# Rescheduling the remaining shared-expert work around routing and the first expert loads, with four residual buffers in the final stage and small schedule changes

A Trainium2 kernel in raw Bass, reviewed for correctness before it was run.

## The reference

~~~python
import numpy as np
import jax
import jax.numpy as jnp
def _softmax(x, axis=-1):
    return jax.nn.softmax(x, axis=axis)
def _gelu(x):
    return jax.nn.gelu(x, approximate=True)
def _silu(x):
    return jax.nn.silu(x)
def _sigmoid(x):
    return jax.nn.sigmoid(x)
def _layernorm(x, axis=-1, eps=1e-05):
    m = jnp.mean(x, axis=axis, keepdims=True)
    v = jnp.var(x, axis=axis, keepdims=True)
    return (x - m) / jnp.sqrt(v + eps)
def _scatter_add(tgt, idx, src, axis=0):
    return tgt.at[idx].add(src)
def _segment_sum(src, seg, n):
    return jax.ops.segment_sum(src, seg, n)
kernel_name = 'mk_sandwich_d1_jaxref_r4_d6cbc8'
def setup_inputs(seed: int=0):
    np.random.seed(seed)
    _w = jnp.asarray
    def _L0_attn_setup():
        import jax, jax.numpy as jnp
        import numpy as np
        B, T, D, N, R = (2, 512, 256, 16, 64)
        key = jax.random.key(seed)
        ks = jax.random.split(key, 8)
        sc = 0.02
        return {'x': jax.random.normal(ks[0], (B, T, D), jnp.float32), 'W_in': jax.random.normal(ks[1], (2 * D, D), jnp.float32) * sc, 'conv_w': jax.random.normal(ks[2], (D, 3), jnp.float32) * sc, 'W_x': jax.random.normal(ks[3], (R + 2 * N, D), jnp.float32) * sc, 'W_dt': jax.random.normal(ks[4], (D, R), jnp.float32) * sc, 'b_dt': jnp.ones((D,), jnp.float32), 'A_log': jnp.full((D, N), -2.0, jnp.float32), 'D_param': jnp.ones((D,), jnp.float32), 'W_C': jax.random.normal(ks[5], (D, N), jnp.float32) * sc, 'W_out': jax.random.normal(ks[6], (D, D), jnp.float32) * sc}
    _L0_attn_in = _L0_attn_setup()
    def _L0_ffn_setup():
        import jax, jax.numpy as jnp
        import numpy as np
        TOP_K = 2
        key = jax.random.key(seed)
        ks = jax.random.split(key, 6)
        B, S, H, F, E = (4, 512, 256, 1024, 8)
        x = jax.random.normal(ks[0], (B, S, H), dtype=jnp.float32)
        gate_w = jax.random.normal(ks[1], (E, H), dtype=jnp.float32) * 0.02
        W1 = jax.random.normal(ks[2], (E, H, F), dtype=jnp.float32) * (1.0 / np.sqrt(H))
        b1 = jnp.zeros((E, F), dtype=jnp.float32)
        W2 = jax.random.normal(ks[3], (E, F, H), dtype=jnp.float32) * (1.0 / np.sqrt(F))
        b2 = jnp.zeros((E, H), dtype=jnp.float32)
        sW1 = jax.random.normal(ks[4], (H, F), dtype=jnp.float32) * (1.0 / np.sqrt(H))
        sb1 = jnp.zeros((F,), dtype=jnp.float32)
        sW2 = jax.random.normal(ks[5], (F, H), dtype=jnp.float32) * (1.0 / np.sqrt(F))
        sb2 = jnp.zeros((H,), dtype=jnp.float32)
        return {'x': x, 'gate_w': gate_w, 'W1': W1, 'b1': b1, 'W2': W2, 'b2': b2, 'sW1': sW1, 'sb1': sb1, 'sW2': sW2, 'sb2': sb2}
    _L0_ffn_in = _L0_ffn_setup()
    _d = {'L0_attn_x': _L0_attn_in['x'], 'L0_attn_W_in': _L0_attn_in['W_in'], 'L0_attn_conv_w': _L0_attn_in['conv_w'], 'L0_attn_W_x': _L0_attn_in['W_x'], 'L0_attn_W_dt': _L0_attn_in['W_dt'], 'L0_attn_b_dt': _L0_attn_in['b_dt'], 'L0_attn_A_log': _L0_attn_in['A_log'], 'L0_attn_D_param': _L0_attn_in['D_param'], 'L0_attn_W_C': _L0_attn_in['W_C'], 'L0_attn_W_out': _L0_attn_in['W_out'], 'L0_ffn_gate_w': _L0_ffn_in['gate_w'], 'L0_ffn_W1': _L0_ffn_in['W1'], 'L0_ffn_b1': _L0_ffn_in['b1'], 'L0_ffn_W2': _L0_ffn_in['W2'], 'L0_ffn_b2': _L0_ffn_in['b2'], 'L0_ffn_sW1': _L0_ffn_in['sW1'], 'L0_ffn_sb1': _L0_ffn_in['sb1'], 'L0_ffn_sW2': _L0_ffn_in['sW2'], 'L0_ffn_sb2': _L0_ffn_in['sb2']}
    _x0 = _d['L0_attn_x']
    _d['L0_attn_x'] = jax.random.normal(jax.random.fold_in(jax.random.key(seed), 1), (4, 1024, 256), dtype=_x0.dtype)
    del _x0
    return _d
def reference(L0_attn_x, L0_attn_W_in, L0_attn_conv_w, L0_attn_W_x, L0_attn_W_dt, L0_attn_b_dt, L0_attn_A_log, L0_attn_D_param, L0_attn_W_C, L0_attn_W_out, L0_ffn_gate_w, L0_ffn_W1, L0_ffn_b1, L0_ffn_W2, L0_ffn_b2, L0_ffn_sW1, L0_ffn_sb1, L0_ffn_sW2, L0_ffn_sb2):
    def _L0_attn_ref(x, W_in, conv_w, W_x, W_dt, b_dt, A_log, D_param, W_C, W_out):
        import jax, jax.numpy as jnp
        import numpy as np
        B, T, D, N, R = (2, 512, 256, 16, 64)
        xz = jnp.einsum('btd,ed->bte', x, W_in)
        xc, z = jnp.split(xz, 2, axis=-1)
        xp = jnp.pad(xc, ((0, 0), (1, 1), (0, 0)))
        xconv = xp[:, :-2] * conv_w[:, 0] + xp[:, 1:-1] * conv_w[:, 1] + xp[:, 2:] * conv_w[:, 2]
        xs = jax.nn.silu(xconv)
        x_dbl = jnp.einsum('btd,ed->bte', xs, W_x)
        dt_param = x_dbl[..., :R]
        Bp = x_dbl[..., R:R + N]
        Cp = x_dbl[..., R + N:]
        dt = jax.nn.softplus(dt_param @ W_dt.T + b_dt) + 1e-05
        A_disc = jnp.exp(-jnp.exp(A_log)[None, None] * dt[..., None])
        Bx = Bp[:, :, None, :] * dt[..., None] * xs[..., None]
        C = Cp @ W_C.T
        def step(s, inp):
            A_t, Bx_t = inp
            s = A_t * s + Bx_t
            return (s, s.sum(-1))
        s0 = jnp.zeros((x.shape[0], D, N), x.dtype)
        _, ssum = jax.lax.scan(step, s0, (A_disc.transpose(1, 0, 2, 3), Bx.transpose(1, 0, 2, 3)))
        ssum = ssum.transpose(1, 0, 2)
        y = C * ssum + D_param * xs
        return jnp.einsum('btd,ed->bte', y, W_out) * jax.nn.silu(z)
    def _L0_ffn_ref(x, gate_w, W1, b1, W2, b2, sW1, sb1, sW2, sb2):
        import jax, jax.numpy as jnp
        import numpy as np
        TOP_K = 2
        B, S, H = x.shape
        E = gate_w.shape[0]
        x_flat = x.reshape(-1, H)
        logits = x_flat @ gate_w.T
        probs = jax.nn.softmax(logits.astype(jnp.float32), axis=-1)
        top_w, sel = jax.lax.top_k(probs, TOP_K)
        top_w = top_w / jnp.sum(top_w, axis=-1, keepdims=True)
        combine = jnp.sum(jax.nn.one_hot(sel, E, dtype=top_w.dtype) * top_w[..., None], axis=1)
        combine = combine.astype(x.dtype)
        h = jax.nn.gelu(jnp.einsum('th,ehf->tef', x_flat, W1) + b1[None], approximate=False)
        y = jnp.einsum('tef,efh->teh', h, W2) + b2[None]
        out = jnp.einsum('teh,te->th', y, combine)
        sh = jax.nn.gelu(x_flat @ sW1 + sb1, approximate=False)
        out = out + sh @ sW2 + sb2
        return out.reshape(B, S, H)
    x = L0_attn_x
    x = x + _layernorm(_L0_attn_ref(_layernorm(x, axis=-1), L0_attn_W_in, L0_attn_conv_w, L0_attn_W_x, L0_attn_W_dt, L0_attn_b_dt, L0_attn_A_log, L0_attn_D_param, L0_attn_W_C, L0_attn_W_out), axis=-1)
    x = x + _layernorm(_L0_ffn_ref(_layernorm(x, axis=-1), L0_ffn_gate_w, L0_ffn_W1, L0_ffn_b1, L0_ffn_W2, L0_ffn_b2, L0_ffn_sW1, L0_ffn_sb1, L0_ffn_sW2, L0_ffn_sb2), axis=-1)
    return x
_drawn_inputs = setup_inputs
def setup_inputs(seed=0):
    import zlib
    import numpy as np
    out = dict(_drawn_inputs(seed))
    spreads = {'L0_attn_b_dt': (1.0, 0.6),
     'L0_attn_A_log': (-2.0, 0.6),
     'L0_attn_D_param': (1.0, 0.2),
     'L0_ffn_b1': (0.0, 0.1),
     'L0_ffn_b2': (0.0, 0.1),
     'L0_ffn_sb1': (0.0, 0.1),
     'L0_ffn_sb2': (0.0, 0.1)}
    factors = {'L0_attn_W_x': 50.436, 'L0_attn_W_dt': 64.0, 'L0_attn_W_C': 47.309}
    for name, (base, spread) in spreads.items():
        noise = np.random.default_rng([zlib.crc32(name.encode()), seed]).standard_normal(out[name].shape)
        drawn = base * np.exp(spread * noise) if base else spread * noise
        out[name] = jnp.asarray(drawn.astype(out[name].dtype))
    for name, factor in factors.items():
        out[name] = (out[name] * factor).astype(out[name].dtype)
    return out
~~~

## The kernel before

This version passed the check below.

Parts that the change does not touch are left out, as marked.

~~~python
import concourse.bass as bass
from concourse import mybir
from contextlib import ExitStack
T, D, F, E, NB, TB = 4096, 256, 1024, 8, 4, 1024
NTOK = T // 128
ROWS = 256
NTILE = (2 * T + E * (ROWS - 1)) // ROWS
NCOL = NTILE * ROWS // 128
CI, CT, CO, CM8, CTH, CTI, CMH, CEP, CP, CR, CV = 0, 128, 256, 384, 392, 408, 448, 456, 457, 458, 586
CW = 650
class Queues:
    ENGINES = ("tensor", "vector", "scalar", "gpsimd", "sync")
    def __init__(self, sem):
        self.items = {e: [] for e in self.ENGINES}
        self.sems = {e: sem("s_" + e) for e in self.ENGINES}
        self.count = {e: 0 for e in self.ENGINES}
    def op(self, engine, fn, *after):
        self.count[engine] += 1
        self.items[engine].append((fn, after, self.sems[engine], 1))
        return (self.sems[engine], self.count[engine], engine)
    def bare(self, engine, fn, *after):
        self.items[engine].append((fn, after, None, 0))
    def dma(self, engine, lane, fn, *after):
        lane.count += 16
        self.items[engine].append((fn, after, lane.sem, 16))
# ... lines 26 to 39 left out
class Ring:
    def __init__(self, bufs):
        self.bufs, self.free, self.at = bufs, [() for _ in bufs], -1
        self.held = set()
    def take(self):
        assert len(self.held) < len(self.bufs)
        self.at = (self.at + 1) % len(self.bufs)
# ... lines 47 to 53 left out
def build(nc, x, W_inT, conv_w, W_xT, W_dtT, b_dt, A_log, D_param, W_CT, W_outT, gate_wT,
          W1, b1, W2, b2, sW1, sb1, sW2, sb2, cst, sel, out):
    f32, bf16, i32, u32 = mybir.dt.float32, mybir.dt.bfloat16, mybir.dt.int32, mybir.dt.uint32
    ALU, ACT, AX = mybir.AluOpType, mybir.ActivationFunctionType, mybir.AxisListType
    x1_d = nc.dram_tensor("x1_d", [T, D], f32, kind="Internal").ap()
    xn_d = nc.dram_tensor("xn_d", [T, D], f32, kind="Internal").ap()
    sh_d = nc.dram_tensor("sh_d", [T, D], f32, kind="Internal").ap()
    z_d = nc.dram_tensor("z_d", [2 * T, D], f32, kind="Internal").ap()
    ctx = ExitStack()
    with ctx:
        def sb(name, shape, dt=f32):
            return ctx.enter_context(nc.sbuf_tensor(name, shape, dt))
        def sem(name):
            return ctx.enter_context(nc.semaphore(name))
# ... lines 68 to 74 left out
        C = sb("C", [128, CW])
        SEL = sb("SEL", [96, 16], bf16)
# ... lines 77 to 95 left out
        texp = sb("texp", [128, NTILE], i32)
        idg = sb("idg", [128, NCOL], i32)
        ids = sb("ids", [128, NCOL], i32)
        stats2 = [sb(f"stats{i}", [128, 8, 6]) for i in range(2)]
        mv2 = [sb(f"mv{i}", [128, 8, 2]) for i in range(2)]
        rs2 = [sb(f"rs{i}", [128, 8]) for i in range(2)]
        nm2 = [sb(f"nm{i}", [128, 8]) for i in range(2)]
        ARENA = 45060
        arena = sb("arena", [128, ARENA])
        at = [0]
        def cut(n):
            at[0] += n
            assert at[0] <= ARENA, at[0]
            return arena[:, at[0] - n:at[0]]
        PSUM = ctx.enter_context(nc.psum_tensor("psum", [128, 8 * 512], f32))
        PS = [PSUM[:, 512 * i:512 * i + 512] for i in range(8)]
        def load(dst, src, name="w"):
            return dma("sync", lane(name), lambda e: e.dma_start(dst, src))
        def rows8(a):
            return a.rearrange("(j p) d -> p j d", p=128)
        ringN = Ring([cut(2048).rearrange("p (c t) -> p c t", c=2) for _ in range(2)])
        hT = cut(2048).rearrange("p (f t) -> p f t", f=8)
        ringO = Ring([cut(512).rearrange("p (j d) -> p j d", j=2) for _ in range(2)])
        kept = at[0]
        ringX1 = Ring([cut(512).rearrange("p (j d) -> p j d", j=2) for _ in range(2)])
        TA = cut(2052)
        TBb = cut(2048)
# ... lines 123 to 131 left out
        bst = [cut(512).bitcast(bf16) for _ in range(2)]
        ringA = Ring([cut(1024) for _ in range(4)])
        ringS = Ring([cut(1024) for _ in range(7)])
        PA, PB = cut(2048), cut(2048)
        yb = PA.rearrange("p (c t) -> p c t", c=2)
        gb = nb = PB.rearrange("p (j d) -> p j d", j=8)
        gen = Ring(PS[4:8])
        bbr = Ring([PSUM[:, 0:1024], PSUM[:, 1024:2048]])
        st = {"ln": 0, ("ln", 0): (), ("ln", 1): (), "TA": (), "TB": (), "PA": (), "PB": (), "hT": (), "u": [(), ()]}
        R = {}
        x_t = {}
        def load_x(b):
            for h in range(4):
                x_t[b, h] = dma("sync", lane(f"x{h}"), lambda e, h=h: e.dma_start(
                    xnb[:, 2 * h:2 * h + 2, :], rows8(x[b])[:, 2 * h:2 * h + 2, :]), *st["TA"])
        load_x(0)
        load(C[:, :], cst)
        load(cw[:, :, :], conv_w.rearrange("(c p) k -> p c k", p=128))
        t_c = load(wxz[:, :, :], W_inT.rearrange("(c p) e -> p c e", p=128))
        z_wx = op("gpsimd", lambda e: e.memset(wx[:, :, :], 0.0))
        wxv = W_xT.rearrange("(c p) e -> p c e", p=128)
        pieces = [(0, 0, 64), (64, 80, 16)] + [(80 + 32 * g, 64, 16) for g in range(3)]
        for to, fr, n in pieces:
            t_wx = dma("sync", lane("wx"), lambda e, to=to, fr=fr, n=n: e.dma_start(
                wx[:, :, to:to + n], wxv[:, :, fr:fr + n]), z_wx)
        load(wdc[0:64, :], W_dtT, "v")
# ... lines 158 to 163 left out
        t_v = load(wg[:, :, :], gate_wT.rearrange("(c p) e -> p c e", p=128), "v")
        load(s1[:, :, :], sW1.rearrange("(c p) f -> p c f", p=128), "s")
        load(s2[:, :, :], sW2.rearrange("(c p) h -> p c h", p=128), "s")
        load(sb1t[:, :], sb1, "s")
        t_s = load(sb2t[:, :], sb2.unsqueeze(0).to_broadcast([128, D]), "s")
        def exp_ln():
            q.bare("scalar", lambda e: e.preload_act_table_set("natural_log_exp_and_others"))
        exp_ln()
        t_ea = op("scalar", lambda e: e.activation(nea[:, :, :], nea[:, :, :], ACT.Exp), t_v)
        t_nea = op("vector", lambda e: e.tensor_scalar(
            nea[:, :, :], nea[:, :, :], -1.0, None, ALU.mult), t_ea)
        def layernorm(src, dst, w, *ready, free=()):
            u = st["ln"] = (st["ln"] + 1) % 2
            stats, mv, rs, nm = stats2[u], mv2[u], rs2[u], nm2[u]
            for j in range(8):
                t = op("vector", lambda e, j=j: e.bn_stats(stats[:, j, :], src(j)), *ready[j])
            for j in range(8):
                t = op("vector", lambda e, j=j: e.bn_aggr(mv[:, j, :], stats[:, j, :]), t, *st["ln", u])
            t = op("vector", lambda e: e.tensor_scalar(rs[:, :], mv[:, :, 1], eps, None, ALU.add), t)
            t = op("gpsimd", lambda e: e.tensor_tensor(rs[:, :], rs[:, :], mhalf, ALU.pow), t)
            yield
            t = op("vector", lambda e: e.scalar_tensor_tensor(
                nm[:, :], mv[:, :, 0], -1.0, rs[:, :], ALU.mult, ALU.mult), t)
            for j in range(8):
                w.append(op("scalar", lambda e, j=j: e.activation(
                    dst(j), src(j), ACT.Identity, bias=nm[:, j:j + 1], scale=rs[:, j:j + 1]), t, *free))
            st["ln", u] = (w[-1],)
            yield
            yield
        def transposed(src, dst, after, free, w):
# ... lines 194 to 198 left out
            for h in range(2):
                w.append([])
                for c in range(2):
                    i, ps, fr = gen.take()
                    for j in range(4):
                        t = op("tensor", lambda e, j=j, c=c, h=h, ps=ps: e.transpose(
                            ps[:, 128 * j:128 * j + 128], src(4 * h + j)[:, 128 * c:128 * c + 128],
                            ident), t_c, after[4 * h + j], *fr)
# ... lines 207 to 212 left out
        def prep_a(b):
            r = R[b] = {"xt": [], "a": []}
            w, xt, a = [], r["xt"], r["a"]
            yield from layernorm(lambda j: xnb[:, j, :], lambda j: xnb[:, j, :], w,
                                 *[(x_t[b, j // 2], t_c) for j in range(8)])
            yield from transposed(lambda j: xnb[:, j, :], xnT, w, st["TB"], xt)
            a += [op("gpsimd", lambda e: e.memset(xcp[:, :, 0:1], 0.0), xt[1][1]),
                  op("gpsimd", lambda e: e.memset(xcp[:, :, 1025:1026], 0.0), xt[1][1])]
            for c in range(2):
                for h in range(2):
                    i, ps, fr = gen.take()
                    for k in range(2):
                        t = op("tensor", lambda e, c=c, h=h, k=k, ps=ps: e.matmul(
                            ps, wxz[:, k, 128 * c:128 * c + 128],
                            xnT[:, k, 512 * h:512 * h + 512], start=k == 0, stop=k == 1), *xt[h], *fr)
                    t = op("scalar", lambda e, c=c, h=h, ps=ps: e.copy(
                        xcp[:, c, 1 + 512 * h:513 + 512 * h], ps), t, xt[1][1])
                    gen.give(i, t)
                    a.append(t)
                    yield
        def prep_b(b):
            p, r = b % 2, R[b]
            xt, a = r["xt"], r["a"]
            cv, txs = [], []
            def conv(c):
                t = op("vector", lambda e: e.tensor_scalar(
                    xs[p][:, c, :], xcp[:, c, 1:1025], cw[:, c, 1:2], None, ALU.mult), *a, *st.get(f"xs{p}", ()))
                t = op("vector", lambda e: e.scalar_tensor_tensor(
                    xs[p][:, c, :], xcp[:, c, 0:1024], cw[:, c, 0:1], xs[p][:, c, :], ALU.mult, ALU.add), t)
                cv.append(op("vector", lambda e: e.scalar_tensor_tensor(
                    xs[p][:, c, :], xcp[:, c, 2:1026], cw[:, c, 2:3], xs[p][:, c, :], ALU.mult, ALU.add), t))
            def gate():
                for g in range(4):
                    i, ps, fr = gen.take()
                    for j in range(2):
                        for k in range(2):
                            t = op("tensor", lambda e, g=g, j=j, k=k, ps=ps: e.matmul(
                                ps[:, 256 * j:256 * j + 256], xnT[:, k, 128 * (2 * g + j):128 * (2 * g + j) + 128],
                                wxz[:, k, 256:512], start=k == 0, stop=k == 1), *xt[1], *fr)
# ... lines 252 to 331 left out
        Y = []
# ... lines 333 to 354 left out
        AHEAD, YOUT = 3, 2
        def main(b):
# ... lines 357 to 377 left out
            for k in range(32):
# ... lines 379 to 395 left out
                if n == 0:
                    S0, i0, t_p = S, i_s, t_sc
                else:
                    t_p = op("gpsimd", lambda e, S=S, S0=S0: e.tensor_tensor(S0, S0, S, ALU.add), t_p, t_sc)
                    ringS.give(i_s, t_p)
                if n == 15:
# ... lines 402 to 407 left out
        def post(b):
            p, r = b % 2, R[b]
            gt = []
            def gated(g, i, ps, t):
                t = op("vector", lambda e: e.tensor_tensor(
                    gb[:, 2 * g:2 * g + 2, :], zsl[p][:, 2 * g:2 * g + 2, :],
                    ps.rearrange("p (j d) -> p j d", j=2), ALU.mult), t, r["zs"], *st["PB"])
                gen.give(i, t)
                gt.extend([t, t])
            held = None
            for g in range(4):
                i, ps, fr = gen.take()
                for j in range(2):
                    for k in range(2):
                        t = op("tensor", lambda e, g=g, j=j, k=k, ps=ps: e.matmul(
                            ps[:, 256 * j:256 * j + 256], yb[:, k, 128 * (2 * g + j):128 * (2 * g + j) + 128],
                            wout[:, k, :], start=k == 0, stop=k == 1), r["y"], *fr)
                st["PA"] = (t,)
                if held:
                    gated(*held)
                held = (g, i, ps, t)
                yield
            gated(*held)
            st[f"zs{p}"] = r["gated"] = (gt[-1],)
            w = []
            yield from layernorm(lambda j: gb[:, j, :], lambda j: gb[:, j, :], w, *[(t,) for t in gt])
            ta = []
            for h in range(4):
                sl = slice(2 * h, 2 * h + 2)
                ix, X1, fx = ringX1.take()
                t_x = dma("sync", lane(f"X{ix}"), lambda e, X1=X1, sl=sl: e.dma_start(
                    X1, rows8(x[b])[:, sl, :]), *fx)
                ta.append(op("gpsimd", lambda e, sl=sl, X1=X1: e.tensor_tensor(
                    gb[:, sl, :], X1, gb[:, sl, :], ALU.add), w[2 * h + 1], t_x))
                ringX1.give(ix, ta[-1])
            o1 = dma("sync", lane("x1"), lambda e: e.dma_start(
                rows8(x1_d[TB * b:TB * (b + 1), :]), gb), ta[3])
            yield
            w = []
            yield from layernorm(lambda j: gb[:, j, :], lambda j: nb[:, j, :], w,
                                 *[(ta[j // 2],) for j in range(8)], free=(o1,))
            o2 = dma("sync", lane("xn"), lambda e: e.dma_start(
                rows8(xn_d[TB * b:TB * (b + 1), :]), nb), w[7])
            r["stored"] = (o1, o2)
            xt = []
            i_n, nT, fn = ringN.take()
            yield from transposed(lambda j: nb[:, j, :], nT, w, fn, xt)
            r["nT"] = (i_n, nT, xt)
            st["PB"] = (o2, xt[1][1])
            i, ps, fr = gen.take()
            for j in range(8):
                for k in range(2):
                    t = op("tensor", lambda e, j=j, k=k, ps=ps: e.matmul(
                        ps[:, 8 * j:8 * j + 8], nT[:, k, 128 * j:128 * j + 128], wg[:, k, :],
                        start=k == 0, stop=k == 1), *xt[j // 4], *fr)
            t = op("scalar", lambda e, ps=ps: e.copy(
                lg[:, 8 * b:8 * b + 8, :], ps[:, 0:64].rearrange("p (j e) -> p j e", j=8)), t)
            gen.give(i, t)
            r["lg"] = t
            yield
        def shared(b, direct=False):
            r = R[b]
            i_n, nT, nts = r["nT"]
            for g in range(4):
                xt = nts[g // 2]
                hw = []
                def out(f, i, ps, t):
                    for a in range(2):
                        t = op("scalar", lambda e, a=a: e.activation(
                            hT[:, f + a, :], ps[:, 256 * a:256 * a + 256], ACT.Gelu if direct else ACT.Identity,
                            bias=sb1t[:, f + a:f + a + 1]), t, *st["hT"])
                        hw.append(t)
                    gen.give(i, t)
                held = None
                for f in range(0, 8, 2):
                    i, ps, fr = gen.take()
                    for a in range(2):
                        for k in range(2):
                            t = op("tensor", lambda e, f=f + a, a=a, k=k, g=g, ps=ps: e.matmul(
                                ps[:, 256 * a:256 * a + 256], s1[:, k, 128 * f:128 * f + 128],
                                nT[:, k, 256 * g:256 * g + 256], start=k == 0, stop=k == 1), t_s, *xt, *fr)
                    if g == 3 and f == 6:
                        ringN.give(i_n, t, r["lg"])
                    if held:
                        out(*held)
                    held = (f, i, ps, t)
                    yield
                out(*held)
                if not direct:
                    hw = [op("scalar", lambda e: e.activation(hT, hT, ACT.Gelu), hw[7])] * 8
                    exp_ln()
                    yield
                    yield
                i, ps, fr = gen.take()
                for j in range(2):
                    for f in range(8):
                        t = op("tensor", lambda e, j=j, f=f, ps=ps: e.matmul(
                            ps[:, 256 * j:256 * j + 256], hT[:, f, 128 * j:128 * j + 128], s2[:, f, :],
                            start=f == 0, stop=f == 7), hw[f], *fr)
                        if f % 4 == 3:
                            yield
                st["hT"] = (t,)
                io, O, fo = ringO.take()
                for j in range(2):
                    t2 = op("vector", lambda e, j=j, ps=ps, O=O: e.tensor_tensor(
                        O[:, j, :], sb2t[:, :], ps[:, 256 * j:256 * j + 256], ALU.add), t, t_s, *fo)
                gen.give(i, t2)
                o = dma("sync", lane(f"sh{io}"), lambda e, g=g, O=O: e.dma_start(
                    rows8(sh_d[TB * b + 256 * g:TB * b + 256 * g + 256, :]), O), t2)
                ringO.give(io, o)
                r.setdefault("sh", []).append(o)
        def chain(*gens):
            for g in gens:
                yield from g
        def part(side, n):
            for _ in range(n):
                next(side, None)
        def experts():
            for b in range(NB - 1):
                while "lg" not in R.get(b, ()):
                    yield
                yield from shared(b)
        beside = experts()
        POST, PREP, NPOST, NPREP = 5, 11, 18, 17
        QUOTA = [0, 1, 1, 2]
        for _ in chain(prep_a(0), prep_b(0)):
            pass
        scaled(0, 0, "vector")
        for b in range(NB):
            ahead = prep_a(b + 1) if b + 1 < NB else iter(())
            late = prep_b(b + 1) if b + 1 < NB else iter(())
            behind = post(b - 1) if b else iter(())
            n_post = n_prep = 0
            for k, _ in enumerate(main(b)):
                if k >= POST:
                    want = -(-NPOST * (k + 1 - POST) // (31 - POST))
                    part(behind, want - n_post)
                    n_post = want
                if k < PREP:
                    part(ahead, 1)
                else:
                    part(ahead, 99)
                    while b and "gated" not in R[b - 1]:
                        part(behind, 1)
                    want = -(-NPREP * (k + 1 - PREP) // (31 - PREP))
                    part(late, want - n_prep)
                    n_prep = want
                part(beside, QUOTA[b])
            part(behind, 99)
            part(late, 99)
            if b + 1 < NB:
                scaled(b + 1, 0, "vector")
        for _ in yout():
            pass
        for _ in post(NB - 1):
            part(beside, 1)
        for _ in beside:
            pass
        last = [(q.sems[e], q.count[e], e) for e in q.ENGINES if q.count[e]]
        for b in range(NB):
            last += list(R[b]["stored"])
        fill = shared(NB - 1, direct=True)
        def filler(n):
            for _ in range(n):
                next(fill, None)
        at[0] = kept
        oh_at = at[0]
        OHp = cut(2 * 4096).rearrange("p (n m) -> p n m", m=128)
        OHq = cut(2 * 32 * NCOL).rearrange("p (n m) -> p n m", m=NCOL)
        rb = cut(256 * 12)
        at3 = [0]
# ... lines 579 to 594 left out
        posf, qf, pf = cut(64), cut(64), cut(64)
        vt, ve, vi = cut(NCOL), cut(NCOL), cut(NCOL).bitcast(i32)
        def dve(fn, *after):
            return op("vector", fn, *after)
        t = dve(lambda e: e.reduce_max(mx, lg[:, :, :], axis=AX.X), *last)
        t = dve(lambda e: e.tensor_tensor(v3(pr), lg[:, :, :], over_e(mx), ALU.subtract), t)
        t = op("scalar", lambda e: e.activation(pr, pr, ACT.Exp), t)
# ... lines 602 to 605 left out
            t = dve(lambda e: e.reduce_max(m, v3(pr), axis=AX.X), t)
            t = dve(lambda e: e.tensor_tensor(v3(eq), v3(pr), over_e(m), ALU.is_equal), t)
            t = dve(lambda e: e.tensor_tensor(v3(eq), v3(eq), over_j(iom8), ALU.mult), t)
            t = dve(lambda e: e.tensor_reduce(ix, v3(eq), axis=AX.X, op=ALU.min), t)
            return dve(lambda e: e.tensor_tensor(v3(oh), over_e(ix), over_j(iom8), ALU.is_equal), t)
        t = best(oh1, m1, t)
        t = dve(lambda e: e.scalar_tensor_tensor(pr, oh1, -2.0, pr, ALU.mult, ALU.add), t)
        t = best(oh2, m2, t)
        t_m = dve(lambda e: e.tensor_tensor(M, oh1, oh2, ALU.add), t)
        filler(5)
        op("tensor", lambda e: e.matmul(PS[0][:, 0:256], tri, M, start=True, stop=True), t_m, *last)
        t = op("tensor", lambda e: e.matmul(PS[1][:, 0:256], ones, M, start=True, stop=True), t_m)
        t = dve(lambda e: e.tensor_copy(tot, PS[1][:, 0:256]), t)
        dve(lambda e: e.tensor_copy(pre, PS[0][:, 0:256]))
        for x8 in range(8):
            t2 = dve(lambda e, x8=x8: e.tensor_tensor_scan(
                v3(inc)[:, :, x8], ones[:, 0:NTOK], v3(tot)[:, :, x8], 0.0, ALU.mult, ALU.add), t)
        t = dve(lambda e: e.tensor_copy(cnt[:, 0:8], v3(inc)[:, NTOK - 1, :]), t2)
        nt3 = ntb.rearrange("p (e i) -> p e i", i=16)
# ... lines 625 to 633 left out
        t = dve(lambda e: e.tensor_scalar(bs, ts, float(ROWS), None, ALU.mult), t)
        t_ex = dve(lambda e: e.tensor_scalar(texp[:, :], texf, 7.0, None, ALU.min), t8)
        t2 = dve(lambda e: e.tensor_tensor(pre, pre, inc, ALU.add), t2)
        t2 = dve(lambda e: e.tensor_tensor(pre, pre, tot, ALU.subtract), t2)
        t = dve(lambda e: e.tensor_tensor(v3(pre), v3(pre), over_j(bs), ALU.add), t, t2)
        for k, oh in enumerate((oh1, oh2)):
            t1 = dve(lambda e, oh=oh: e.tensor_tensor(oh, oh, pre, ALU.mult), t)
            t1 = dve(lambda e, k=k, oh=oh: e.reduce_sum(posf[:, 32 * k:32 * k + 32], v3(oh), axis=AX.X), t1)
        t = dve(lambda e: e.tensor_copy(posi, posf), t1)
        tq = dve(lambda e: e.tensor_scalar(qi, posi, 7, None, ALU.logical_shift_right), t)
        tp = dve(lambda e: e.tensor_scalar(pi, posi, 127, None, ALU.bitwise_and), t)
        tq = dve(lambda e: e.tensor_copy(qf, qi), tq)
        tp = dve(lambda e: e.tensor_copy(pf, pi), tp)
        filler(15)
        TAB = PS[2][:, 0:NCOL]
        for h in range(4):
            sl = slice(16 * h, 16 * h + 16)
            t = dve(lambda e, sl=sl: e.tensor_tensor(
                OHq[:, sl, :], qf[:, sl].unsqueeze(2).to_broadcast([128, 16, NCOL]),
                i128[:, 0:NCOL].unsqueeze(1).to_broadcast([128, 16, NCOL]), ALU.is_equal), tq)
            t1 = dve(lambda e, sl=sl: e.tensor_tensor(
                OHp[:, sl, :], pf[:, sl].unsqueeze(2).to_broadcast([128, 16, 128]),
                i128.unsqueeze(1).to_broadcast([128, 16, 128]), ALU.is_equal), tp)
            t = dve(lambda e, sl=sl: e.tensor_tensor(
                OHq[:, sl, :], OHq[:, sl, :], vtok[:, sl].unsqueeze(2).to_broadcast([128, 16, NCOL]), ALU.mult), t)
            for n in range(16 * h, 16 * h + 16):
                t2 = op("tensor", lambda e, n=n: e.matmul(
                    TAB, OHp[:, n, :], OHq[:, n, :], start=n == 0, stop=n == 63), t, t1)
            if h < 3:
                filler(3)
        for _ in fill:
            pass
        t = dve(lambda e: e.tensor_scalar(vt, TAB, float(2 * T), None, ALU.add), t2)
        t_v2 = dve(lambda e: e.tensor_copy(ids[:, :], vt), t)
        t_idg = dve(lambda e: e.tensor_scalar(idg[:, :], ids[:, :], T - 1, None, ALU.bitwise_and), t_v2)
        t = dve(lambda e: e.tensor_tensor(z, m1, m2, ALU.add))
        t = dve(lambda e: e.reciprocal(z, z), t)
        dve(lambda e: e.tensor_tensor(wts[:, 0, :], m1, z, ALU.mult), t)
        t_w = dve(lambda e: e.tensor_tensor(wts[:, 1, :], m2, z, ALU.mult), t)
        w1v = W1.rearrange("e (c p) f -> e p c f", p=128)
        w2v = W2.rearrange("e (c p) h -> e p c h", p=128)
        NW = 2
        ringW = Ring([(cut(2048).rearrange("p (c f) -> p c f", c=2),
                       cut(2048).rearrange("p (c h) -> p c h", c=8), cut(8), cut(256)) for _ in range(NW)])
        ringG = Ring([cut(512).rearrange("p (j d) -> p j d", j=2) for _ in range(3)])
        ringX = Ring([cut(512).rearrange("p (c t) -> p c t", c=2) for _ in range(2)])
        ringH = Ring([cut(2048).rearrange("p (f t) -> p f t", f=8) for _ in range(2)])
        ringY = Ring([cut(512).rearrange("p (j d) -> p j d", j=2) for _ in range(3)])
        pX, pH, pY = Ring(PS[0:2]), Ring(PS[3:6]), Ring(PS[6:8])
        done = [(q.sems[e], q.count[e], e) for e in ("tensor", "scalar", "vector")]
        regs = {}
        def read(i):
            def fn(e):
                regs[i] = e.value_load(texp[0:1, i:i + 1], min_val=0, max_val=E - 1)
                return e.dma_start(Ws[i][1][0], w1v[bass.ds(regs[i], 1)].squeeze(0))
            return fn
        def piece(i, n, src):
            return lambda e: e.dma_start(Ws[i][1][n], src(regs[i]))
        Ws, G, XT = {}, {}, {}
        def weights(i):
            iw, W, fw = ringW.take()
            Ws[i] = (iw, W)
            ln = lane(f"W{iw}")
            dma("sync", ln, read(i), t_ex, *fw, *last)
            dma("sync", ln, piece(i, 1, lambda v: w2v[bass.ds(v, 1)].squeeze(0)))
            dma("sync", ln, piece(i, 2, lambda v: b1[bass.ds(v, 1)].squeeze(0)))
            Ws[i] += (dma("sync", ln, piece(i, 3, lambda v: b2[bass.ds(v, 1)].to_broadcast([128, D]))),)
        def gather(i):
            ig, g, fg = ringG.take()
            for j in range(2):
                t = dma("gpsimd", lane(f"G{ig}"), lambda e, g=g, j=j: e.indirect_dma_start(
                    g[:, j, :], None, xn_d,
                    bass.IndirectOffsetOnAxis(ap=idg[:, 2 * i + j:2 * i + j + 1].bitcast(u32), axis=0)),
                    t_idg, *fg, *last)
            G[i] = (ig, g, t)
        def turn(i):
            ig, g, t_g = G[i]
            ix_, ps, fr = pX.take()
            for c in range(2):
                for j in range(2):
                    t = op("tensor", lambda e, c=c, j=j, ps=ps, g=g: e.transpose(
                        ps[:, 256 * c + 128 * j:256 * c + 128 * j + 128], g[:, j, 128 * c:128 * c + 128],
                        ident), t_g, *done, *fr)
            ringG.give(ig, t)
            ixs, xT, fx = ringX.take()
            t_x = op("vector", lambda e, ps=ps, xT=xT: e.tensor_copy(
                xT, ps.rearrange("p (c t) -> p c t", c=2)), t, *fx)
            pX.give(ix_, t_x)
            XT[i] = (ixs, xT, t_x)
        for i in range(min(NW, NTILE)):
            weights(i)
        for i in range(3):
            gather(i)
        turn(0)
        scat = []
        for i in range(NTILE):
            iw, (w1, w2, bb1, bb2), t_wt = Ws[i]
            ixs, xT, t_x = XT[i]
            ih, h, fh = ringH.take()
            hw = []
            for f in range(0, 8, 2):
                ip, ps, fr = pH.take()
                for a in range(2):
                    for k in range(2):
                        t = op("tensor", lambda e, f=f + a, a=a, k=k, ps=ps, w1=w1, xT=xT: e.matmul(
                            ps[:, 256 * a:256 * a + 256], w1[:, k, 128 * f:128 * f + 128], xT[:, k, :],
                            start=k == 0, stop=k == 1), t_x, t_wt, *fr)
                for a in range(2):
                    t2 = op("scalar", lambda e, f=f + a, a=a, ps=ps, h=h, bb1=bb1: e.activation(
                        h[:, f, :], ps[:, 256 * a:256 * a + 256], ACT.Gelu, bias=bb1[:, f:f + 1]), t, t_wt, *fh)
                    hw.append(t2)
                pH.give(ip, t2)
            ringX.give(ixs, t)
            if i + 1 < NTILE:
                turn(i + 1)
            ip, ps, fr = pY.take()
            for j in range(2):
                for f in range(8):
                    t = op("tensor", lambda e, j=j, f=f, ps=ps, h=h, w2=w2: e.matmul(
                        ps[:, 256 * j:256 * j + 256], h[:, f, 128 * j:128 * j + 128], w2[:, f, :],
                        start=f == 0, stop=f == 7), hw[f], *fr)
            ringH.give(ih, t)
            iy, y, fy = ringY.take()
            for j in range(2):
                t2 = op("vector", lambda e, j=j, ps=ps, y=y, bb2=bb2: e.tensor_tensor(
                    y[:, j, :], bb2, ps[:, 256 * j:256 * j + 256], ALU.add), t, t_wt, *fy)
            pY.give(ip, t2)
# ... lines 761 to 763 left out
            for j in range(2):
                o = dma("gpsimd", lane(f"Y{iy}"), lambda e, i=i, j=j, y=y: e.indirect_dma_start(
                    z_d, bass.IndirectOffsetOnAxis(ap=ids[:, 2 * i + j:2 * i + j + 1].bitcast(u32), axis=0),
                    y[:, j, :], None, bounds_check=2 * T - 1, oob_is_err=False), t2, t_v2)
            ringY.give(iy, o)
            scat = (scat + [o])[-3:]
            if i + NW < NTILE:
                weights(i + NW)
        at[0] = oh_at
        ringL = Ring([tuple(cut(2048).rearrange("p (j d) -> p j d", j=8) for _ in range(2)) for _ in range(3)])
        assert at[0] <= oh_at + 2 * 4096 + 2 * 32 * NCOL
        at[0] = 0
        ringZ = Ring([tuple(cut(512).rearrange("p (j d) -> p j d", j=2) for _ in range(2)) for _ in range(6)])
        assert at[0] <= kept
        free_z = [*done, *[t for b in range(NB) for t in R[b]["sh"]]]
        Lb = {}
        for b in range(NB):
            if b < 3:
                Lb[b] = ringL.take()
        def load_l(b):
            il, (XX, S), fl = Lb[b]
            rows = slice(TB * b, TB * (b + 1))
            dma("sync", lane(f"L{il}"), lambda e, rows=rows, S=S: e.dma_start(
                S, rows8(sh_d[rows, :])), *done, *R[b]["sh"], *fl)
            Lb[b] += (dma("sync", lane(f"L{il}"), lambda e, rows=rows, XX=XX: e.dma_start(
                XX, rows8(x1_d[rows, :])), *R[b]["stored"], *fl),)
        for b in range(3):
            load_l(b)
        def finish(b, norm, w):
            il, (XX, S), fl, t_l = Lb[b]
            for _ in norm:
                pass
            outs = []
            for h in range(4):
                sl = slice(2 * h, 2 * h + 2)
                t = dve(lambda e, sl=sl: e.tensor_tensor(
                    XX[:, sl, :], XX[:, sl, :], S[:, sl, :], ALU.add), w[2 * h + 1], t_l)
                outs.append(dma("sync", lane(f"out{h}"), lambda e, sl=sl: e.dma_start(
                    rows8(out[b])[:, sl, :], XX[:, sl, :]), t))
            ringL.give(il, *outs)
        held = None
        for b in range(NB):
            if b == 3:
                Lb[b] = ringL.take()
                load_l(b)
            il, (XX, S), fl, t_l = Lb[b]
            sw = []
            for g in range(4):
                iz, Z, fz = ringZ.take()
                for k in range(2):
                    r0 = T * k + TB * b + 256 * g
                    t_z = dma("sync", lane(f"Z{iz}"), lambda e, k=k, Z=Z, r0=r0: e.dma_start(
                        Z[k], rows8(z_d[r0:r0 + 256, :])), *scat, *last, *fz)
                for j in range(2 * g, 2 * g + 2):
                    n = 8 * b + j
                    for k in range(2):
                        t = dve(lambda e, j=j, n=n, k=k, S=S, Z=Z: e.scalar_tensor_tensor(
                            S[:, j, :], Z[k][:, j % 2, :], wts[:, k, n:n + 1], S[:, j, :], ALU.mult, ALU.add),
                            t_z, t_l, t_w, *([t] if k else []))
                    sw.append((t,))
                ringZ.give(iz, t)
# ... lines 825 to 831 left out
        block = ctx.enter_context(nc.Block())
        @block.tensor
        def _(eng):
            q.play("tensor", eng)
        @block.vector
        def _(eng):
            q.play("vector", eng)
        @block.scalar
        def _(eng):
            q.play("scalar", eng)
        @block.gpsimd
        def _(eng):
            q.play("gpsimd", eng)
        @block.sync
        def _(eng):
            q.play("sync", eng)
            for ln in lanes.values():
                eng.wait_ge(ln.sem, ln.count)
def kernel(**inputs):
    import numpy as np
# ... lines 852 to 889 left out
    aps = {n: nc.dram_tensor(n, v.shape, mb.dt.from_np(v.dtype), kind="ExternalInput").ap()
           for n, v in arrays.items()}
    out = nc.dram_tensor("out", (NB, TB, D), mb.dt.float32, kind="ExternalOutput").ap()
# ... lines 893 to 896 left out
~~~

## The change

Shared-expert work left over after the last `post` used to be drained before routing began. It now joins the fill work interleaved with routing, and each 256-token group picks the direct Gelu path once the scan phase has ended. The first weight loads and token gathers are queued before the rest of that fill, so their DMAs run beside it. The final stage takes one residual buffer pair per batch from dead routing scratch, so all four loads can go out at once. The sign flip of `nea` moves to GpSimd, and the preparation offsets are retuned.

~~~diff
--- before.py
+++ after.py
@@ -169,9 +169,9 @@
         def exp_ln():
             q.bare("scalar", lambda e: e.preload_act_table_set("natural_log_exp_and_others"))
         exp_ln()
         t_ea = op("scalar", lambda e: e.activation(nea[:, :, :], nea[:, :, :], ACT.Exp), t_v)
-        t_nea = op("vector", lambda e: e.tensor_scalar(
+        t_nea = op("gpsimd", lambda e: e.tensor_scalar(
             nea[:, :, :], nea[:, :, :], -1.0, None, ALU.mult), t_ea)
         def layernorm(src, dst, w, *ready, free=()):
             u = st["ln"] = (st["ln"] + 1) % 2
             stats, mv, rs, nm = stats2[u], mv2[u], rs2[u], nm2[u]
@@ -464,18 +464,19 @@
                 lg[:, 8 * b:8 * b + 8, :], ps[:, 0:64].rearrange("p (j e) -> p j e", j=8)), t)
             gen.give(i, t)
             r["lg"] = t
             yield
-        def shared(b, direct=False):
+        def shared(b):
             r = R[b]
             i_n, nT, nts = r["nT"]
             for g in range(4):
-                xt = nts[g // 2]
+                xt, direct = nts[g // 2], "direct" in st
+                fn = ACT.Gelu if direct else ACT.Identity
                 hw = []
-                def out(f, i, ps, t):
+                def out(f, i, ps, t, fn=fn):
                     for a in range(2):
                         t = op("scalar", lambda e, a=a: e.activation(
-                            hT[:, f + a, :], ps[:, 256 * a:256 * a + 256], ACT.Gelu if direct else ACT.Identity,
+                            hT[:, f + a, :], ps[:, 256 * a:256 * a + 256], fn,
                             bias=sb1t[:, f + a:f + a + 1]), t, *st["hT"])
                         hw.append(t)
                     gen.give(i, t)
                 held = None
@@ -495,8 +496,9 @@
                 out(*held)
                 if not direct:
                     hw = [op("scalar", lambda e: e.activation(hT, hT, ACT.Gelu), hw[7])] * 8
                     exp_ln()
+                    yield
                     yield
                     yield
                 i, ps, fr = gen.take()
                 for j in range(2):
@@ -527,9 +529,9 @@
                 while "lg" not in R.get(b, ()):
                     yield
                 yield from shared(b)
         beside = experts()
-        POST, PREP, NPOST, NPREP = 5, 11, 18, 17
+        POST, PREP, NPOST, NPREP = 5, 9, 18, 17
         QUOTA = [0, 1, 1, 2]
         for _ in chain(prep_a(0), prep_b(0)):
             pass
         scaled(0, 0, "vector")
@@ -560,14 +562,13 @@
         for _ in yout():
             pass
         for _ in post(NB - 1):
             part(beside, 1)
-        for _ in beside:
-            pass
+        st["direct"] = True
         last = [(q.sems[e], q.count[e], e) for e in q.ENGINES if q.count[e]]
         for b in range(NB):
             last += list(R[b]["stored"])
-        fill = shared(NB - 1, direct=True)
+        fill = chain(beside, shared(NB - 1))
         def filler(n):
             for _ in range(n):
                 next(fill, None)
         at[0] = kept
@@ -611,9 +612,10 @@
         t = best(oh1, m1, t)
         t = dve(lambda e: e.scalar_tensor_tensor(pr, oh1, -2.0, pr, ALU.mult, ALU.add), t)
         t = best(oh2, m2, t)
         t_m = dve(lambda e: e.tensor_tensor(M, oh1, oh2, ALU.add), t)
-        filler(5)
+        FILL = 4
+        filler(8)
         op("tensor", lambda e: e.matmul(PS[0][:, 0:256], tri, M, start=True, stop=True), t_m, *last)
         t = op("tensor", lambda e: e.matmul(PS[1][:, 0:256], ones, M, start=True, stop=True), t_m)
         t = dve(lambda e: e.tensor_copy(tot, PS[1][:, 0:256]), t)
         dve(lambda e: e.tensor_copy(pre, PS[0][:, 0:256]))
@@ -643,9 +645,8 @@
         tq = dve(lambda e: e.tensor_scalar(qi, posi, 7, None, ALU.logical_shift_right), t)
         tp = dve(lambda e: e.tensor_scalar(pi, posi, 127, None, ALU.bitwise_and), t)
         tq = dve(lambda e: e.tensor_copy(qf, qi), tq)
         tp = dve(lambda e: e.tensor_copy(pf, pi), tp)
-        filler(15)
         TAB = PS[2][:, 0:NCOL]
         for h in range(4):
             sl = slice(16 * h, 16 * h + 16)
             t = dve(lambda e, sl=sl: e.tensor_tensor(
@@ -655,22 +656,20 @@
                 OHp[:, sl, :], pf[:, sl].unsqueeze(2).to_broadcast([128, 16, 128]),
                 i128.unsqueeze(1).to_broadcast([128, 16, 128]), ALU.is_equal), tp)
             t = dve(lambda e, sl=sl: e.tensor_tensor(
                 OHq[:, sl, :], OHq[:, sl, :], vtok[:, sl].unsqueeze(2).to_broadcast([128, 16, NCOL]), ALU.mult), t)
+            filler(FILL)
             for n in range(16 * h, 16 * h + 16):
                 t2 = op("tensor", lambda e, n=n: e.matmul(
                     TAB, OHp[:, n, :], OHq[:, n, :], start=n == 0, stop=n == 63), t, t1)
-            if h < 3:
-                filler(3)
-        for _ in fill:
-            pass
         t = dve(lambda e: e.tensor_scalar(vt, TAB, float(2 * T), None, ALU.add), t2)
         t_v2 = dve(lambda e: e.tensor_copy(ids[:, :], vt), t)
         t_idg = dve(lambda e: e.tensor_scalar(idg[:, :], ids[:, :], T - 1, None, ALU.bitwise_and), t_v2)
         t = dve(lambda e: e.tensor_tensor(z, m1, m2, ALU.add))
         t = dve(lambda e: e.reciprocal(z, z), t)
         dve(lambda e: e.tensor_tensor(wts[:, 0, :], m1, z, ALU.mult), t)
         t_w = dve(lambda e: e.tensor_tensor(wts[:, 1, :], m2, z, ALU.mult), t)
+        routing_end = at[0]
         w1v = W1.rearrange("e (c p) f -> e p c f", p=128)
         w2v = W2.rearrange("e (c p) h -> e p c h", p=128)
         NW = 2
         ringW = Ring([(cut(2048).rearrange("p (c f) -> p c f", c=2),
@@ -679,9 +678,9 @@
         ringX = Ring([cut(512).rearrange("p (c t) -> p c t", c=2) for _ in range(2)])
         ringH = Ring([cut(2048).rearrange("p (f t) -> p f t", f=8) for _ in range(2)])
         ringY = Ring([cut(512).rearrange("p (j d) -> p j d", j=2) for _ in range(3)])
         pX, pH, pY = Ring(PS[0:2]), Ring(PS[3:6]), Ring(PS[6:8])
-        done = [(q.sems[e], q.count[e], e) for e in ("tensor", "scalar", "vector")]
+        table = [(q.sems["vector"], q.count["vector"], "vector")]
         regs = {}
         def read(i):
             def fn(e):
                 regs[i] = e.value_load(texp[0:1, i:i + 1], min_val=0, max_val=E - 1)
@@ -693,9 +692,9 @@
         def weights(i):
             iw, W, fw = ringW.take()
             Ws[i] = (iw, W)
             ln = lane(f"W{iw}")
-            dma("sync", ln, read(i), t_ex, *fw, *last)
+            dma("sync", ln, read(i), t_ex, *fw, *table, *last)
             dma("sync", ln, piece(i, 1, lambda v: w2v[bass.ds(v, 1)].squeeze(0)))
             dma("sync", ln, piece(i, 2, lambda v: b1[bass.ds(v, 1)].squeeze(0)))
             Ws[i] += (dma("sync", ln, piece(i, 3, lambda v: b2[bass.ds(v, 1)].to_broadcast([128, D]))),)
         def gather(i):
@@ -703,9 +702,9 @@
             for j in range(2):
                 t = dma("gpsimd", lane(f"G{ig}"), lambda e, g=g, j=j: e.indirect_dma_start(
                     g[:, j, :], None, xn_d,
                     bass.IndirectOffsetOnAxis(ap=idg[:, 2 * i + j:2 * i + j + 1].bitcast(u32), axis=0)),
-                    t_idg, *fg, *last)
+                    t_idg, *fg, *table, *last)
             G[i] = (ig, g, t)
         def turn(i):
             ig, g, t_g = G[i]
             ix_, ps, fr = pX.take()
@@ -723,8 +722,11 @@
         for i in range(min(NW, NTILE)):
             weights(i)
         for i in range(3):
             gather(i)
+        for _ in fill:
+            pass
+        done = [(q.sems[e], q.count[e], e) for e in ("tensor", "scalar", "vector")]
         turn(0)
         scat = []
         for i in range(NTILE):
             iw, (w1, w2, bb1, bb2), t_wt = Ws[i]
@@ -769,26 +771,25 @@
             scat = (scat + [o])[-3:]
             if i + NW < NTILE:
                 weights(i + NW)
         at[0] = oh_at
-        ringL = Ring([tuple(cut(2048).rearrange("p (j d) -> p j d", j=8) for _ in range(2)) for _ in range(3)])
-        assert at[0] <= oh_at + 2 * 4096 + 2 * 32 * NCOL
+        ringL = Ring([tuple(cut(2048).rearrange("p (j d) -> p j d", j=8) for _ in range(2)) for _ in range(NB)])
+        assert at[0] <= routing_end
         at[0] = 0
         ringZ = Ring([tuple(cut(512).rearrange("p (j d) -> p j d", j=2) for _ in range(2)) for _ in range(6)])
         assert at[0] <= kept
         free_z = [*done, *[t for b in range(NB) for t in R[b]["sh"]]]
         Lb = {}
         for b in range(NB):
-            if b < 3:
-                Lb[b] = ringL.take()
+            Lb[b] = ringL.take()
         def load_l(b):
             il, (XX, S), fl = Lb[b]
             rows = slice(TB * b, TB * (b + 1))
             dma("sync", lane(f"L{il}"), lambda e, rows=rows, S=S: e.dma_start(
                 S, rows8(sh_d[rows, :])), *done, *R[b]["sh"], *fl)
             Lb[b] += (dma("sync", lane(f"L{il}"), lambda e, rows=rows, XX=XX: e.dma_start(
                 XX, rows8(x1_d[rows, :])), *R[b]["stored"], *fl),)
-        for b in range(3):
+        for b in range(NB):
             load_l(b)
         def finish(b, norm, w):
             il, (XX, S), fl, t_l = Lb[b]
             for _ in norm:
@@ -802,11 +803,8 @@
                     rows8(out[b])[:, sl, :], XX[:, sl, :]), t))
             ringL.give(il, *outs)
         held = None
         for b in range(NB):
-            if b == 3:
-                Lb[b] = ringL.take()
-                load_l(b)
             il, (XX, S), fl, t_l = Lb[b]
             sw = []
             for g in range(4):
                 iz, Z, fz = ringZ.take()
~~~

## The check

The check is the build for the chip, then a run in the instruction-level simulator with its race detector on. The run must end, and the outputs must be finite and agree with the reference within bounds. The ways it can end:

A. it passes
B. a data race: two accesses to the same memory (SBUF, PSUM or DRAM) that nothing orders, a PSUM bank conflict among them
C. a semaphore race: a wait that different increments can meet, or an increment or clear that is not ordered with a wait and can change what the wait sees
D. deadlock or hang: instructions wait on each other for ever, whether the build finds the cycle, the simulator stops, or the run times out
E. NaN or inf turns up in an output or on the way
F. wrong values: finite, but they differ from the reference by more than the check allows
G. a read of memory that was never written or still holds another tile's data, or an access out of bounds
H. the build refuses the kernel: no space, an operand or instruction that the hardware rules do not allow, or a check of the builder such as low-precision accumulation
I. the chip stops the program with an error

## The review, before the run

**Early weights and gathers.** These now wait on `*table, *last` instead of following the drained fill. `table` is the vector count after `t_w`, and `last` covers every engine's earlier work plus all `stored` DMAs. Their targets, `ringW` and `ringG`, are cut after `routing_end`. The remaining fill touches only `ringN`, `hT` and `ringO`, which lie below `kept` (7168 words), plus fixed tensors and `gen`. There is no overlap, and `xn_d` is complete through `stored`.

**PSUM.** Routing uses banks 0, 1 and 2, and `gen` uses banks 4–7. `pX`, `pH` and `pY` reuse 0–1, 3–5 and 6–7. `done` is now taken after `for _ in fill` and before `turn(0)`, whose transposes wait on it. All later tensor work sits behind that wait, so no expert matmul can meet a fill read of banks 4–7. The TAB accumulation stays alone in bank 2.

**Deadlock.** Every token names an operation already appended, so append order is a valid order for the in-order queues. Moving weights ahead of later `sh` stores on sync delays those stores but makes no cycle.

**Ring occupancy.** A group without direct Gelu now yields 4+3+4 = 11 times, so `shared` takes 44 steps and returns its `ringN` slot on step 37. Assume four yields in the hidden part of `transposed`.
- `lg` of batch 0 appears near k=25 of `main(1)`, leaving about 7 steps there and 32 in `main(2)`. Slot 0 returns near k=29 of `main(2)`.
- `post(2)` takes its slot near k=19 of `main(3)`, when only batch 1 is held.
- The quota of 2 in `main(3)` reaches call 81 (batch 1's give) near k=20, before `post(3)` takes.
- A few hidden yields either way do not use up the margin.

For `gen`, post, prep and shared each hold at most one slot at a visible yield, so among these three a fourth take is legal.

**Mode switch.** `direct` is read once per group and `fn=fn` binds it for `out`. A group begun with Identity still gets its full-tile Gelu, and a direct group fills `hw` with eight tokens. `st["hT"]` orders reuse across the generators. `next(fill, None)` tolerates exhaustion, and the drain ensures four `sh` tokens per batch.

**PREP 9.** Preparation is flushed by `part(ahead, 99)`, and the loop on `"gated"` now runs one extra post step at k=9. `post` already needs `r["y"]` at k=5, so the previous batch's output stage should have published its tokens before `prep_b` starts. LayerNorm instances still do not overlap beyond two slots.

**ringL.** NTILE is 39 and NCOL is 78. Four pairs need 16384 words. OHp, OHq and `rb` take 8192+4992+3072 = 16256, the three position cuts add 192 and the three table cuts add 234, giving at least 16682. The assertion therefore holds and `ringW` is untouched.

Their visible readers are vector, scalar or tensor operations inside `done`, which the S load waits on; XX follows it on the same sync queue. `texp`, `idg` and `ids` are separate tensors.

`wts` is read until the end and its allocation is not shown. If it were cut from `rb`, slot 3's load would race with the combine. Its role beside `idg` and `ids` suggests a fixed tensor. This place deserves the least trust.

**Final stage.** `ringZ` takes 6144 words, covering only `ringN` and `hT`. It stops exactly where `ringO` begins, so late `sh` stores are not overwritten. Lane L3 carries two DMAs, waited on as a total of 32.

**nea.** The GpSimd operation is SBUF to SBUF, exact, and waits on `t_ea`. The token keeps its name, so consumers that wait on `t_nea` follow the new engine. Those consumers are not shown, which is a small risk.

**Numerics.** Direct Gelu applies the same bias and function as the two-step path. No dtype changes.

A 0.87, B 0.05, C 0.01, D 0.01, E 0.01, F 0.02, G 0.01, H 0.02, I 0.00

Forecast: A

## The result

The version passed the check.

## An earlier try

An earlier version of this change gave wrong values:

~~~text
output 0 (4, 1024, 256): relative error 3.281e-02 (under 2e-2 is asked for); farthest at (2, 533, 236): -0.7360141277313232 for -0.2513415515422821
~~~

From that version to this one:

~~~diff
--- before.py
+++ after.py
@@ -464,23 +464,24 @@
                 lg[:, 8 * b:8 * b + 8, :], ps[:, 0:64].rearrange("p (j e) -> p j e", j=8)), t)
             gen.give(i, t)
             r["lg"] = t
             yield
         def shared(b):
             r = R[b]
             i_n, nT, nts = r["nT"]
             for g in range(4):
                 xt, direct = nts[g // 2], "direct" in st
+                fn = ACT.Gelu if direct else ACT.Identity
                 hw = []
-                def out(f, i, ps, t):
+                def out(f, i, ps, t, fn=fn):
                     for a in range(2):
                         t = op("scalar", lambda e, a=a: e.activation(
-                            hT[:, f + a, :], ps[:, 256 * a:256 * a + 256], ACT.Gelu if direct else ACT.Identity,
+                            hT[:, f + a, :], ps[:, 256 * a:256 * a + 256], fn,
                             bias=sb1t[:, f + a:f + a + 1]), t, *st["hT"])
                         hw.append(t)
                     gen.give(i, t)
                 held = None
                 for f in range(0, 8, 2):
                     i, ps, fr = gen.take()
                     for a in range(2):
                         for k in range(2):
                             t = op("tensor", lambda e, f=f + a, a=a, k=k, g=g, ps=ps: e.matmul(
@@ -790,19 +791,19 @@
         for b in range(NB):
             load_l(b)
         def finish(b, norm, w):
             il, (XX, S), fl, t_l = Lb[b]
             for _ in norm:
                 pass
             outs = []
             for h in range(4):
                 sl = slice(2 * h, 2 * h + 2)
-                t = op("gpsimd", lambda e, sl=sl: e.tensor_tensor(
+                t = dve(lambda e, sl=sl: e.tensor_tensor(
                     XX[:, sl, :], XX[:, sl, :], S[:, sl, :], ALU.add), w[2 * h + 1], t_l)
                 outs.append(dma("sync", lane(f"out{h}"), lambda e, sl=sl: e.dma_start(
                     rows8(out[b])[:, sl, :], XX[:, sl, :]), t))
             ringL.give(il, *outs)
         held = None
         for b in range(NB):
             il, (XX, S), fl, t_l = Lb[b]
             sw = []
             for g in range(4):
~~~

## Which parts matter

Each of these was run through the same check:

- the change without its part at lines 173 to 477 (from `t_nea = op("vector", lambda e: e.tensor_scalar(`) of the kernel before: passed the check

## Why

**Mode switch inside `shared`.** This is the likely place of the earlier try's fault. `xt, direct = nts[g // 2], "direct" in st` now gives `direct` a new value on each group's trip. The operations are lambdas stored in a queue and called only in `q.play`, after all building is done.

In the earlier try the activation's lambda read `direct` itself. It therefore saw the value left by that generator's last group. A batch that straddles `st["direct"] = True` ends with `direct` true. Its earlier groups had already appended the full-tile Gelu under `if not direct`, so at play time their Identity turned into Gelu and Gelu was applied twice. The check reported no race and nothing non-finite; it reported values off by 3.281e-02 against 2e-2.

The farthest point, (2, 533, 236), is token 533 of batch 2, in group 533 // 256 = 2. `experts()` ends with `shared(2)`, and a step count from the visible yields, with a guess for the hidden ones, puts the switch late in that batch. The location fits.

In the final version `fn = ACT.Gelu if direct else ACT.Identity`, taken as the default in `def out(f, i, ps, t, fn=fn)`, fixes the function when the group is built. The old `direct` parameter never changed within a generator, so its late read did no harm.

**What the tries decide.** The step to the passing version also moved the add in `finish` from GpSimd to VectorE, so the two edits are not separated. With the part at lines 173 to 477 left out, `direct` stays a constant False parameter and every group takes the two-step path; that passed. The rescheduling thus passes without the mode switch. Neither the switch nor the GpSimd sign flip of `nea` is needed for right values.

**Arena.** With NTILE = 39 and NCOL = 78, three pairs took 12288 words under the old bound 8192 + 4992 = 13184. Four take 16384, which would fail that bound. The new one, `routing_end`, lies at least 8192 + 4992 + 3072 + 192 + 234 = 16682 words past `oh_at`, and is recorded before `ringW` is cut. Slot 3 lies over the end of `OHq`, `rb` and what follows. Its S load waits on `*done`, and its XX load follows on the same sync queue. Had a value still needed in the combine, such as `wts`, been cut there, slot 3 would have overwritten it. The run shows no such conflict.

**Early expert DMAs.** `ringW` and `ringG` lie after `routing_end`. The fill still to come uses `ringN`, `hT` and `ringO`, below `kept`. `*last` contains every `stored` DMA, so the gathers read a complete `xn_d`. On sync, the weight loads stand ahead of later `sh` stores but wait only on work appended before them, so no cycle forms.

**PSUM.** `gen` has banks 4–7 and the table sum has bank 2, so the `start` flags of interleaved fill matmuls cannot clear its accumulation. The expert rings reuse banks 4–7. `done` is taken after the drain, and `turn(0)` waits on it, so every later matmul on the in-order tensor queue follows the fill's reads. Taking `done` at its old place was not run; the wait on `t_x` might still order those reads.

**Step counts.** The fill amounts, the extra yield and PREP 9 change the interleaving, and the last two can also change which group is the first to run direct. `next(fill, None)` tolerates exhaustion and the drain finishes the rest. How much margin PREP 9 leaves depends partly on omitted lines; the run shows that this setting works.

## On a chip

The direct path issues no `exp_ln()` after its Gelu, as was already so for the last batch before the change. No preload of a Gelu table is visible in either path, so a chip run depends on the right activation table being made active. The Trainium skill's page "ScalarE: Activation LUTs" says that a function missing from the active set gives wrong results without a fault, and that the compiler back end normally places a load before each activation that needs one. Nothing shown says whether the simulator models this, and no chip run or timing is shown.

## The review in hindsight

The forecast was right. The deciding step was "`direct` is read once per group and `fn=fn` binds it for `out`", which is the point that best explains the earlier try's failure. The review did not spell out why the binding matters: the lambdas run only in `q.play`, so an unbound `direct` would take the last group's value.

The arena step has real slips. "Slot 3 now covers `rb`, `posf` and `qf`" leaves out that the slot starts at word 12288, inside `OHq`, which ends at 13184, and it names `posf` and `qf`, which lie past the slot's end at word 16384. The readers of `OHq` are tensor and vector operations within `done`, so the conclusion stands. The doubt about `wts` was fair and the run closed it. The ring counts rested on a stated guess of four hidden yields.

## What to carry to other kernels

In kernels that queue closures and play them later, check every name a closure reads when a constant parameter becomes a per-trip local. Bind the value where the operation is queued, and ask what happens to a generator that straddles the mode switch, because the result can be wrong values with no race. When dead scratch takes more buffers, add up the words against the mark where still-live memory begins, and see that each load waits for the scratch's last reads and writes on every engine that touches it.
